# A change to a kernel

A Trainium2 kernel in Tile. Each change is traced through the code before it is run; then its result is given, and at the end why.

## The kernel

This version passes the check below. Parts that the changes do not touch are left out, as marked.

~~~python
from contextlib import ExitStack
import concourse.bass as bass
import concourse.tile as tile
from concourse import mybir
from concourse.masks import make_identity, make_upper_triangular
from concourse._compat import with_exitstack
F32 = mybir.dt.float32
AF = mybir.ActivationFunctionType
ALU = mybir.AluOpType
AX = mybir.AxisListType
PSUM = bass.MemoryType.PSUM
P = 128
B = 2
S = 64
L = S * S
NC = L // P
C = 128
NH = 4
HD = C // NH
GROUP = 4
E1 = 64
FF = 512
E2 = 8
def row_bcast(v: bass.AP, n: int) -> bass.AP:
    return bass.AP(tensor=v.tensor, offset=v.offset, ap=[[0, P], [1, n]])
def column(v: bass.AP) -> bass.AP:
    return v.rearrange("(p o) -> p o", o=1)
class Net:
    def __init__(self, ctx, tc, ins, out):
        self.tc, self.nc = tc, tc.nc
        self.ins, self.out = ins, out
        nc = self.nc
        self.const = ctx.enter_context(tc.tile_pool(name="const", bufs=1))
        self.small = ctx.enter_context(tc.tile_pool(name="small", bufs=4))
        self.x = self.const.tile([P, B * NC, C], F32, tag="x", name="x")
        src = ins["x"].rearrange("b h w c -> (b h w) c").rearrange("(g p) c -> p g c", p=P)
        for g in range(0, B * NC, 8):
            nc.sync.dma_start(out=self.x[:, g : g + 8, :], in_=src[:, g : g + 8, :])
        self.ident = self.const.tile([P, P], F32, tag="ident", name="ident")
        make_identity(nc, self.ident)
        g4 = self.small.tile([P, C // GROUP], F32, tag="g4", name="g4")
        nc.vector.tensor_reduce(
            g4, self.ident.rearrange("p (g k) -> p g k", k=GROUP), AX.X, ALU.add
        )
        self.gmat = self.const.tile([P, C], F32, tag="gmat", name="gmat")
        nc.vector.tensor_scalar(
            self.gmat.rearrange("p (g k) -> p g k", k=GROUP),
            g4.unsqueeze(2).broadcast_to([P, C // GROUP, GROUP]),
            1.0 / GROUP,
            None,
            ALU.mult,
        )
    def load(self, pool, name, shape, src):
        t = pool.tile(shape, F32, tag=name, name=name)
        self.nc.sync.dma_start(out=t, in_=src)
        return t
    def load_T(self, pool, ps, name, src, rows, cols):
        nc = self.nc
        raw = self.small.tile([P, P], F32, tag="rawT", name=f"{name}_raw")
        nc.sync.dma_start(out=raw[:rows, :cols], in_=src)
        pt = ps.tile([P, 512], F32, tag="misc", name=f"{name}_ps")
        nc.tensor.transpose(pt[:cols, :rows], raw[:rows, :cols], self.ident[:rows, :rows])
        t = pool.tile([cols, rows], F32, tag=name, name=name)
        nc.scalar.copy(t, pt[:cols, :rows])
        return t
    def rstd(self, out, var, eps, n):
        nc = self.nc
        v = self.small.tile([P, n], F32, tag=f"rs_v{n}", name="rs_v")
        nc.vector.tensor_scalar(v, var, eps, None, ALU.add)
        s = self.small.tile([P, n], F32, tag=f"rs_s{n}", name="rs_s")
        nc.scalar.activation(s, v, AF.Sqrt)
        r = self.small.tile([P, n], F32, tag=f"rs_r{n}", name="rs_r")
        nc.vector.reciprocal(r, s)
        q = self.small.tile([P, n], F32, tag=f"rs_q{n}", name="rs_q")
        nc.vector.tensor_tensor(q, r, r, ALU.mult)
        nc.vector.tensor_tensor(q, q, v, ALU.mult)
        nc.vector.tensor_scalar(q, q, -0.5, 1.5, ALU.mult, ALU.add)
        nc.vector.tensor_tensor(out, r, q, ALU.mult)
    def group_stats(self, ps, b, xT=None):
        nc = self.nc
        st = self.small.tile([P, NC // 4, 6], F32, tag="gst", name=f"gst{b}")
        for g in range(NC // 4):
            pt = ps.tile([P, 512], F32, tag="misc", name=f"gt{b}_{g}")
            for i in range(4):
                nc.tensor.transpose(
                    pt[:, i * P : (i + 1) * P], self.x[:, b * NC + 4 * g + i, :], self.ident
                )
            nc.vector.bn_stats(st[:, g, :], pt)
            if xT is not None:
                nc.scalar.copy(xT[:, g * 512 : (g + 1) * 512], pt)
        mv = self.small.tile([P, 2], F32, tag="gmv", name=f"gmv{b}")
        nc.vector.bn_aggr(mv, st)
        pm = ps.tile([P, 512], F32, tag="misc", name=f"gpm{b}")
        nc.tensor.matmul(pm[:, 0:1], lhsT=self.gmat, rhs=mv[:, 0:1], start=True, stop=True)
        gm = self.small.tile([P, 1], F32, tag="gm", name=f"gm{b}")
        nc.vector.tensor_copy(gm, pm[:, 0:1])
        d = self.small.tile([P, 1], F32, tag="gd", name=f"gd{b}")
        nc.vector.tensor_tensor(d, mv[:, 0:1], gm, ALU.subtract)
        v = self.small.tile([P, 1], F32, tag="gv", name=f"gv{b}")
        nc.vector.scalar_tensor_tensor(v, d, d, mv[:, 1:2], ALU.mult, ALU.add)
        pv = ps.tile([P, 512], F32, tag="misc", name=f"gpv{b}")
        nc.tensor.matmul(pv[:, 0:1], lhsT=self.gmat, rhs=v, start=True, stop=True)
        gr = self.small.tile([P, 1], F32, tag="gr", name=f"gr{b}")
        self.rstd(gr, pv[:, 0:1], 1e-5, 1)
        return gm, gr
    def ln_stats(self, src, n, eps, tag):
        nc = self.nc
        mv = self.small.tile([P, n, 2], F32, tag=f"lmv{n}", name=f"mv_{tag}")
        for i in range(n):
            st = self.small.tile([P, 6], F32, tag="lst", name=f"st_{tag}{i}")
            nc.vector.bn_stats(st, src[:, i, :])
            nc.vector.bn_aggr(mv[:, i, :], st)
        r = self.small.tile([P, n], F32, tag=f"lr{n}", name=f"r_{tag}")
        self.rstd(r, mv[:, :, 1], eps, n)
        return mv, r
    def normalize(self, out, src, mv, r, i):
        self.nc.vector.tensor_scalar(
            out, src, mv[:, i, 0:1], r[:, i : i + 1], ALU.subtract, ALU.mult
        )
    def ln_T(self, pool, ps, b, xnT, tag, add_back=False):
        nc = self.nc
        mv, r = self.ln_stats(self.x[:, b * NC : (b + 1) * NC, :], NC, 1e-5, f"{tag}{b}")
        for g in range(NC // 4):
            pt = ps.tile([P, 512], F32, tag="misc", name=f"{tag}t{b}_{g}")
            xn = pool.tile([P, 4, C], F32, tag="xn", name=f"{tag}xn{b}_{g}", bufs=2)
# ... lines 126 to 133 left out
    def softmax_rows(self, ap, ps, tag, operands, scale):
        nc = self.nc
        sx = ap.tile([P, L], F32, tag="sx", name=f"sx{tag}", bufs=2)
        mx = self.small.tile([P, 8], F32, tag="mx", name=f"mx{tag}")
        for kb in range(8):
            sc = ps.tile([P, 512], F32, tag="sc", name=f"sc{tag}_{kb}", bufs=3)
# ... lines 140 to 150 left out
        neg = self.small.tile([P, 1], F32, tag="neg", name=f"neg{tag}")
        nc.vector.tensor_reduce(neg, mx, AX.X, ALU.max, negate=True)
        rs = self.small.tile([P, 2], F32, tag="rs", name=f"rs{tag}")
        for h in range(2):
            half = sx[:, h * (L // 2) : (h + 1) * (L // 2)]
            nc.scalar.activation(half, half, AF.Exp, bias=neg, accum_out=rs[:, h : h + 1])
        ri = self.small.tile([P, 1], F32, tag="ri", name=f"ri{tag}", bufs=8)
        nc.vector.tensor_tensor(ri, rs[:, 0:1], rs[:, 1:2], ALU.add)
        nc.vector.reciprocal(ri, ri)
        return sx, ri
    def transposed_probs(self, ap, ps, tag, sx, kb):
        nc = self.nc
        pt = ps.tile([P, 4, P], F32, tag="pt", name=f"pt{tag}_{kb}", bufs=2)
        for i in range(4):
            k0 = kb * 512 + i * P
            nc.tensor.transpose(pt[:, i, :], sx[:, k0 : k0 + P], self.ident)
        pr = ap.tile([P, 4, P], F32, tag="pr", name=f"pr{tag}_{kb}", bufs=3)
        if kb % 2:
            nc.vector.tensor_copy(pr, pt)
        else:
            nc.scalar.copy(pr, pt)
        return pr
    def layer0(self):
        nc, tc, ins = self.nc, self.tc, self.ins
        with ExitStack() as st:
            wp = st.enter_context(tc.tile_pool(name="l0w", bufs=1))
            ap = st.enter_context(tc.tile_pool(name="l0a", bufs=1))
            ps = st.enter_context(tc.tile_pool(name="l0p", bufs=2, space=PSUM))
            w = self.load(wp, "wqkv", [P, 3 * C], ins["L0_conv_w_qkv"])
            phT = self.load_T(wp, ps, "phT", ins["L0_conv_pos_emb_h"], 2 * S - 1, HD)
            pwT = self.load_T(wp, ps, "pwT", ins["L0_conv_pos_emb_w"], 2 * S - 1, HD)
            ka = ap.tile([P, L], F32, tag="ka", name="ka")
            for lo in (0, 32):
                nc.vector.tensor_copy(
                    ka[32:64, lo * S : (lo + 32) * S].rearrange("p (x y) -> p x y", y=S),
                    self.ident[32:64, 32:64].unsqueeze(2).broadcast_to([32, 32, S]),
                )
            nc.vector.tensor_copy(
                ka[64:128, :].rearrange("p (x y) -> p x y", y=S),
                self.ident[64:128, 64:128].unsqueeze(1).broadcast_to([S, S, S]),
            )
            for b in range(B):
                xT = ap.tile([P, L], F32, tag="xT", name=f"l0xT{b}", bufs=2)
                gm, gr = self.group_stats(ps, b, xT)
                nc.vector.tensor_scalar(xT, xT, gm, gr, ALU.subtract, ALU.mult)
                v = ap.tile([P, NC, C], F32, tag="v", name=f"l0v{b}", bufs=2)
                for g in range(NC // 4):
                    pv = ps.tile([P, 4, C], F32, tag="misc", name=f"l0pv{b}_{g}")
                    for i in range(4):
                        nc.tensor.matmul(
                            pv[:, i, :],
                            lhsT=xT[:, (4 * g + i) * P : (4 * g + i + 1) * P],
                            rhs=w[:, 2 * C :],
                            start=True,
                            stop=True,
                        )
                    nc.scalar.copy(v[:, 4 * g : 4 * g + 4, :], pv)
                for h in range(NH):
                    self.l0_head(ap, ps, b, h, xT, w, phT, pwT, ka, v)
    def l0_head(self, ap, ps, b, h, xT, w, phT, pwT, ka, v):
        nc = self.nc
        t = f"l0_{b}_{h}"
        hs = slice(h * HD, (h + 1) * HD)
        qa = ap.tile([P, 2, L], F32, tag="qa", name=f"qa{t}")
        for blk in range(8):
            cols = slice(blk * 512, (blk + 1) * 512)
            pq = ps.tile([P, 512], F32, tag="misc", name=f"pq{t}_{blk}")
            nc.tensor.matmul(pq[:HD], lhsT=w[:, hs], rhs=xT[:, cols], start=True, stop=True)
            nc.scalar.copy(qa[:HD, 0, cols], pq[:HD])
            nc.vector.tensor_copy(qa[:HD, 1, cols], pq[:HD])
            pk = ps.tile([P, 512], F32, tag="misc", name=f"pk{t}_{blk}")
            nc.tensor.matmul(
                pk[:HD],
                lhsT=w[:, C + h * HD : C + (h + 1) * HD],
                rhs=xT[:, cols],
                start=True,
                stop=True,
            )
            nc.scalar.activation(ka[:HD, cols], pk[:HD], AF.Copy, scale=float(HD) ** -0.5)
        for g in range(8):
            pw = ps.tile([P, 8, S], F32, tag="misc", name=f"pw{t}_{g}")
# ... lines 232 to 243 left out
            ph = ps.tile([P, 8, S], F32, tag="misc", name=f"ph{t}_{g}")
# ... lines 245 to 256 left out
        for q4 in range(NC // 4):
            oT = ps.tile([P, 4, P], F32, tag="oT", name=f"oT{t}_{q4}", bufs=1)
# ... lines 259 to 282 left out
            os = ap.tile([HD, 4, P], F32, tag="os", name=f"os{t}_{q4}", bufs=2)
            nc.scalar.copy(os, oT[:HD])
            po = ps.tile([P, 4, HD], F32, tag="misc", name=f"po{t}_{q4}")
# ... lines 286 to 292 left out
    def layer1(self):
        nc, tc, ins = self.nc, self.tc, self.ins
        with ExitStack() as st:
            wp = st.enter_context(tc.tile_pool(name="l1w", bufs=1))
            ps = st.enter_context(tc.tile_pool(name="l1p", bufs=3, space=PSUM))
            big = st.enter_context(tc.tile_pool(name="l1b", bufs=1))
            names = ("l", "r", "lg", "rg", "og")
            wcat = wp.tile([P, 5 * C], F32, tag="wcat", name="wcat")
            bcat = wp.tile([P, 5 * C], F32, tag="bcat", name="bcat")
# ... lines 302 to 312 left out
            xnT = big.tile([P, B * L], F32, tag="a", name="l1xnT")
            with tc.tile_pool(name="l1y", bufs=2) as yp:
                for b in range(B):
                    gm, gr = self.group_stats(ps, b)
                    pb = ps.tile([P, 512], F32, tag="misc", name=f"l1pb{b}")
# ... lines 318 to 325 left out
                    gb = yp.tile([P, 2, C], F32, tag="gb", name=f"l1gb{b}")
                    nc.vector.tensor_copy(gb.rearrange("p i c -> p (i c)"), pb[:, : 2 * C])
                    for g in range(4):
                        ch = b * NC + 8 * g
                        y = yp.tile([P, 8, C], F32, tag="y", name=f"l1y{b}_{g}")
# ... lines 331 to 340 left out
                        for half in range(2):
                            pt = ps.tile([P, 512], F32, tag="misc", name=f"l1pt{b}_{g}_{half}")
# ... lines 343 to 352 left out
            lr = big.tile([P, 2, C, S], F32, tag="lr", name="lr")
            gate = big.tile([P, S, C], F32, tag="gate", name="gate")
            with tc.tile_pool(name="l1t", bufs=3) as tp:
                for j in range(S):
                    rows = xnT[:, j::S]
                    p1 = ps.tile([P, 512], F32, tag="misc", name=f"l1p1_{j}")
                    nc.tensor.matmul(p1, lhsT=rows, rhs=wcat[:, :512], start=True, stop=True)
                    p2 = ps.tile([P, C], F32, tag="og", name=f"l1p2_{j}")
                    nc.tensor.matmul(p2, lhsT=rows, rhs=wcat[:, 512:], start=True, stop=True)
                    t = tp.tile([P, 5 * C], F32, tag="t", name=f"l1t{j}")
# ... lines 363 to 372 left out
            tri = big.tile([P, S, C], F32, tag="a", name="tri")
            for d8 in range(C // 8):
                pt = ps.tile([P, 8, S], F32, tag="misc", name=f"l1tri{d8}")
# ... lines 376 to 392 left out
            yT = big.tile([P, B * S, S], F32, tag="lr", name="l1yT")
            for g in range(S // 8):
# ... lines 395 to 406 left out
                for half in range(2):
                    j0 = 8 * g + 4 * half
                    pt = ps.tile([P, 4, P], F32, tag="misc", name=f"l1yt{g}_{half}")
# ... lines 410 to 415 left out
            for g in range(B * NC // 4):
                pt = ps.tile([P, 4, C], F32, tag="misc", name=f"l1o{g}")
# ... lines 418 to 431 left out
    def layer2_attn(self):
        nc, tc, ins = self.nc, self.tc, self.ins
        pos_w = ins["L2_attn_pos_rev"]
        with ExitStack() as st:
            wp = st.enter_context(tc.tile_pool(name="l2w", bufs=1))
            ap = st.enter_context(tc.tile_pool(name="l2a", bufs=1))
            ps = st.enter_context(tc.tile_pool(name="l2p", bufs=2, space=PSUM))
            flip = wp.tile([P, P], F32, tag="flip", name="flip")
# ... lines 440 to 449 left out
            toe = wp.tile([P, L], F32, tag="toe", name="toe")
            with tc.tile_pool(name="l2r", bufs=1) as rp:
                rev = rp.tile([P, L], F32, tag="rev", name="rev")
# ... lines 453 to 456 left out
                for g in range(L // 512):
                    cols = slice(g * 512, (g + 1) * 512)
                    pf = ps.tile([P, 512], F32, tag="misc", name=f"l2flip{g}")
                    nc.tensor.matmul(pf, lhsT=flip, rhs=rev[:, cols], start=True, stop=True)
                    nc.scalar.copy(toe[:, cols], pf)
            late = wp.tile([P, P], F32, tag="late", name="late")
            nc.vector.tensor_copy(late, toe[:, 0:1].broadcast_to([P, P]))
            tri = wp.tile([P, P], F32, tag="tri", name="tri")
# ... lines 465 to 479 left out
            for b in range(B):
                xnT = ap.tile([P, L], F32, tag="xnT", name=f"l2xnT{b}")
                self.ln_T(ap, ps, b, xnT, "l2", add_back=True)
                qT = ap.tile([P, L], F32, tag="qT", name=f"l2qT{b}")
                kT = ap.tile([P, L], F32, tag="kT", name=f"l2kT{b}")
                v = ap.tile([P, NC, C], F32, tag="v", name=f"l2v{b}")
                for g in range(L // 512):
                    cols = slice(g * 512, (g + 1) * 512)
                    for dst, wt, bt in ((qT, wq, bq), (kT, wk, bk)):
                        pq = ps.tile([P, 512], F32, tag="misc", name=f"l2pq{b}_{g}")
                        nc.tensor.matmul(pq, lhsT=wt, rhs=xnT[:, cols], start=True, stop=True)
                        nc.scalar.activation(dst[:, cols], pq, AF.Silu, bias=bt)
                    pv = ps.tile([P, 4, C], F32, tag="misc", name=f"l2pv{b}_{g}")
                    for i in range(4):
                        n = 4 * g + i
                        nc.tensor.matmul(
                            pv[:, i, :],
                            lhsT=xnT[:, n * P : (n + 1) * P],
                            rhs=wv,
# ... lines 499 to 502 left out
                    nc.vector.tensor_tensor(
                        vs, pv, bv.unsqueeze(1).broadcast_to([P, 4, C]), ALU.add
                    )
                    nc.scalar.activation(vs, vs, AF.Silu)
                suf = ap.tile([P, C], F32, tag="suf", name=f"suf{b}")
                nc.vector.memset(suf, 0.0)
                for qb in range(L // 512 - 1, -1, -1):
                    selfT = self.l2_scores(ap, ps, b, qb, qT, kT, v, tri)
                    pos = self.l2_positions(ps, b, qb, v, toe, late, suf)
                    self.l2_output(ap, ps, b, qb, selfT, pos, xnT, wu, bu, lg, lb, wf, bf)
    def l2_scores(self, ap, ps, b, qb, qT, kT, v, tri):
        nc = self.nc
        nk = 4 * qb + 4
        q0 = qb * 512
        av = ps.tile([P, 512], F32, tag="av", name=f"l2av{b}_{qb}", bufs=1)
        root = float(HD) ** -0.5
        def scores(k):
            off = max(0, k - 4 * qb) * P
            out = []
            for pair in range(2):
                t = f"{b}_{qb}_{k}_{pair}"
                sc = ps.tile([P, 2, 512], F32, tag="sc", name=f"l2sc{t}")
                for i in range(2):
                    h = 2 * pair + i
                    hs = slice(h * HD, (h + 1) * HD)
                    nc.tensor.matmul(
                        sc[:, i, off:],
                        lhsT=kT[hs, k * P : (k + 1) * P],
                        rhs=qT[hs, q0 + off : q0 + 512],
                        start=True,
                        stop=True,
                    )
                es = ap.tile([P, 2, 512], F32, tag="es", name=f"l2es{t}", bufs=6)
                part = es[:, :, off:]
                nc.scalar.activation(part, sc[:, :, off:], AF.Square, scale=root)
                nc.scalar.activation(part, part, AF.Silu)
                if k >= 4 * qb:
                    diag = es[:, :, off : off + P]
                    nc.vector.tensor_tensor(
                        diag, diag, tri.unsqueeze(1).broadcast_to([P, 2, P]), ALU.mult
                    )
                out.append(es)
            return k, off, out
        def values(k, off, out):
            for h in range(NH):
                hs = slice(h * HD, (h + 1) * HD)
                nc.tensor.matmul(
                    av[hs, off:],
                    lhsT=v[:, k, hs],
                    rhs=out[h // 2][:, h % 2, off:],
                    start=(k == 0),
                    stop=(k == nk - 1),
                )
        ahead = scores(0)
        for k in range(1, nk):
            now, ahead = ahead, scores(k)
            values(*now)
        values(*ahead)
        selfT = ap.tile([P, 512], F32, tag="selfT", name=f"l2sT{b}_{qb}", bufs=2)
        nc.vector.tensor_copy(selfT, av)
        return selfT
    def l2_positions(self, ps, b, qb, v, toe, late, suf):
        nc = self.nc
        pos = ps.tile([P, 4, C], F32, tag="pos", name=f"l2pos{b}_{qb}", bufs=1)
        for i in range(3, -1, -1):
            n = 4 * qb + i
            last = n == NC - 1
            for k in range(n + 1):
# ... lines 571 to 577 left out
            if not last:
                nc.tensor.matmul(pos[:, i, :], lhsT=late, rhs=suf, start=False, stop=True)
            nc.vector.tensor_tensor(suf, suf, v[:, n, :], ALU.add)
        return pos
    def l2_output(self, ap, ps, b, qb, selfT, pos, xnT, wu, bu, lg, lb, wf, bf):
        nc = self.nc
        t = f"{b}_{qb}"
        a = ap.tile([P, 4, 2 * C], F32, tag="cat", name=f"l2a{t}", bufs=2)
        nc.vector.tensor_copy(a[:, :, C:], pos)
        pt = ps.tile([P, 4, C], F32, tag="misc", name=f"l2st{t}")
# ... lines 588 to 595 left out
        u = ap.tile([P, 4, 2 * C], F32, tag="u", name=f"l2u{t}")
        for half in range(2):
            pu = ps.tile([P, 2, 2 * C], F32, tag="misc", name=f"l2pu{t}_{half}")
# ... lines 599 to 614 left out
        aT = ap.tile([P, 2, 512], F32, tag="aT", name=f"l2aT{t}")
        for k in range(2):
            pa = ps.tile([P, 4, P], F32, tag="misc", name=f"l2pa{t}_{k}")
# ... lines 618 to 620 left out
        po = ps.tile([P, 4, C], F32, tag="misc", name=f"l2po{t}")
# ... lines 622 to 630 left out
        o = ap.tile([P, 4, C], F32, tag="o", name=f"l2o{t}")
        nc.vector.tensor_tensor(o, po, bf.unsqueeze(1).broadcast_to([P, 4, C]), ALU.add)
        n0 = b * NC + 4 * qb
        xs = self.x[:, n0 : n0 + 4, :].rearrange("p i c -> p (i c)")
# ... lines 635 to 637 left out
    def layer2_ffn(self):
        nc, tc, ins = self.nc, self.tc, self.ins
        EG = 4
        with ExitStack() as st:
            wp = st.enter_context(tc.tile_pool(name="f2w", bufs=1))
            ap = st.enter_context(tc.tile_pool(name="f2a", bufs=1))
            ps = st.enter_context(tc.tile_pool(name="f2p", bufs=3, space=PSUM))
            ws = st.enter_context(tc.tile_pool(name="f2s", bufs=4))
            gwT = self.load_T(wp, ps, "gwT", ins["L2_ffn_gate_w"], E1, C)
            gb = wp.tile([P, 1], F32, tag="gb", name="f2gb")
            b2 = wp.tile([P, C], F32, tag="b2", name="f2b2")
# ... lines 649 to 652 left out
            b1 = wp.tile([E1, FF], F32, tag="b1", name="f2b1")
            nc.sync.dma_start(out=b1, in_=ins["L2_ffn_weight1"][:, C, :])
            b1T = wp.tile([P, FF // P, E1], F32, tag="b1T", name="f2b1T")
            for c in range(FF // P):
                pt = ps.tile([P, 512], F32, tag="misc", name=f"f2b1_{c}")
# ... lines 658 to 661 left out
            xn = ap.tile([P, B * NC, C], F32, tag="xn_all", name="f2xn")
            pr = ap.tile([P, L], F32, tag="pr", name="f2pr")
            for b in range(B):
                rows = slice(b * E1, (b + 1) * E1)
                mv, r = self.ln_stats(self.x[:, b * NC : (b + 1) * NC, :], NC, 1e-5, f"f2{b}")
                for g in range(NC // 4):
                    pt = ps.tile([P, 512], F32, tag="misc", name=f"f2t{b}_{g}")
# ... lines 669 to 675 left out
                    xT = ap.tile([P, 512], F32, tag="xT", name=f"f2xT{b}_{g}", bufs=2)
                    nc.scalar.copy(xT, pt)
                    pl = ps.tile([P, 512], F32, tag="misc", name=f"f2l{b}_{g}")
# ... lines 679 to 682 left out
            neg = self.small.tile([P, 1], F32, tag="neg", name="f2neg")
            nc.vector.tensor_reduce(neg, pr, AX.X, ALU.max, negate=True)
            sm = self.small.tile([P, 1], F32, tag="f2sm", name="f2sm")
# ... lines 686 to 688 left out
            m8 = self.small.tile([P, 8], F32, tag="m8", name="f2m8")
            nc.vector.max(m8, pr)
            rest = ap.tile([P, L], F32, tag="rest", name="f2rest")
            nc.vector.match_replace(out=rest, in_to_replace=m8, in_values=pr, imm_value=0.0)
            nc.vector.tensor_tensor(pr, pr, rest, ALU.subtract)
            prT = ap.tile([P, NC, P], F32, tag="rest", name="f2prT")
            for g in range(NC // 4):
                pt = ps.tile([P, 4, P], F32, tag="misc", name=f"f2prT{g}")
# ... lines 697 to 700 left out
            pool = wp.tile([P, B, E1], F32, tag="pool", name="f2pool")
            for b in range(B):
                pp = ps.tile([P, 512], F32, tag="misc", name=f"f2pp{b}")
# ... lines 704 to 712 left out
            NF = FF // P
            ph = ps.tile([P, E1, NF, B], F32, tag="ph", name="f2ph", bufs=1)
            w1 = ins["L2_ffn_weight1"]
            for g in range(E1 // EG):
                wt = ws.tile([P, EG, FF], F32, tag="w1", name=f"f2w1_{g}")
# ... lines 718 to 729 left out
            hid = wp.tile([P, E1, NF, B], F32, tag="hid", name="f2hid")
# ... lines 731 to 737 left out
            po = ps.tile([P, B, E1], F32, tag="po", name="f2po", bufs=1)
            w2 = ins["L2_ffn_weight2"]
            for g in range(E1 // EG):
                wt = ws.tile([P, EG, NF, C], F32, tag="w2", name=f"f2w2_{g}")
# ... lines 742 to 755 left out
            oT = wp.tile([P, P], F32, tag="oT", name="f2oT")
            nc.scalar.copy(oT, po.rearrange("p b e -> p (b e)"))
            pt = ps.tile([P, 512], F32, tag="misc", name="f2ot")
            nc.tensor.transpose(pt[:, :P], oT, self.ident)
            eo = wp.tile([P, C], F32, tag="eo", name="f2eo")
            nc.vector.tensor_tensor(eo, pt[:, :C], b2, ALU.add)
            for b in range(B):
                rows = slice(b * E1, (b + 1) * E1)
                for g in range(NC // 4):
                    pt = ps.tile([P, 4, C], F32, tag="misc", name=f"f2y{b}_{g}")
# ... lines 766 to 776 left out
    def layer3_attn(self):
        nc, tc, ins = self.nc, self.tc, self.ins
        with ExitStack() as st:
            wp = st.enter_context(tc.tile_pool(name="l3w", bufs=1))
            ap = st.enter_context(tc.tile_pool(name="l3a", bufs=1))
            ps = st.enter_context(tc.tile_pool(name="l3p", bufs=2, space=PSUM))
# ... lines 783 to 788 left out
            for b in range(B):
                xnT = ap.tile([P, L], F32, tag="xnT", name=f"l3xnT{b}")
                self.ln_T(ap, ps, b, xnT, "l3")
                qT = ap.tile([P, L], F32, tag="qT", name=f"l3qT{b}")
                kT = ap.tile([P, L], F32, tag="kT", name=f"l3kT{b}")
                v = ap.tile([P, NC, C], F32, tag="v", name=f"l3v{b}")
                for g in range(L // 512):
                    cols = slice(g * 512, (g + 1) * 512)
                    for dst, wt, bt in ((qT, wqT, bq), (kT, wkT, bk)):
                        pq = ps.tile([P, 512], F32, tag="misc", name=f"l3pq{b}_{g}")
                        nc.tensor.matmul(pq, lhsT=wt, rhs=xnT[:, cols], start=True, stop=True)
                        nc.scalar.activation(dst[:, cols], pq, AF.Identity, bias=bt)
                    pv = ps.tile([P, 4, C], F32, tag="misc", name=f"l3pv{b}_{g}")
# ... lines 802 to 816 left out
                for q in range(NC):
# ... lines 818 to 828 left out
                    o = ps.tile([P, C], F32, tag="oT", name=f"o{t}", bufs=1)
# ... lines 830 to 841 left out
    def layer3_ffn(self):
        nc, tc, ins = self.nc, self.tc, self.ins
        G = B * NC
        with ExitStack() as st:
            wp = st.enter_context(tc.tile_pool(name="f3w", bufs=1))
            ap = st.enter_context(tc.tile_pool(name="f3a", bufs=1))
            ps = st.enter_context(tc.tile_pool(name="f3p", bufs=2, space=PSUM))
# ... lines 849 to 853 left out
            eb = wp.tile([P, 4, C], F32, tag="eb", name="f3eb")
# ... lines 855 to 859 left out
            xnT = ap.tile([P, B, L], F32, tag="xnT", name="f3xnT")
            lg = ap.tile([P, G, E2], F32, tag="lg", name="f3lg")
            pl = ps.tile([P, G, E2], F32, tag="lg", name="f3pl", bufs=1)
# ... lines 863 to 873 left out
            mx = ap.tile([P, G], F32, tag="mx", name="f3mx")
# ... lines 875 to 878 left out
            pe = ap.tile([P, G, E2 + 6], F32, tag="pe", name="f3pe")
            nc.vector.memset(pe, -1.0)
            nc.scalar.activation(pe[:, :, :E2], lg, AF.Exp)
            top = ap.tile([P, G, 8], F32, tag="top", name="f3top")
# ... lines 883 to 885 left out
            rest = ap.tile([P, G, E2 + 6], F32, tag="rest", name="f3rest")
# ... lines 887 to 893 left out
            ri = ap.tile([P, G], F32, tag="ri", name="f3ri")
            nc.vector.tensor_tensor(ri, top[:, :, 0], top[:, :, 1], ALU.add)
            nc.vector.reciprocal(ri, ri)
            wt = ap.tile([P, G, 32], F32, tag="wt", name="f3wt")
# ... lines 898 to 903 left out
            for g4 in range(G // 4):
                pt = ps.tile([P, 512], F32, tag="misc", name=f"f3wT{g4}")
# ... lines 906 to 910 left out
                wT = ap.tile([P, P], F32, tag="wT", name=f"f3wTs{g4}", bufs=2)
                nc.scalar.copy(wT, pt[:, :P])
                pb = ps.tile([P, 4, C], F32, tag="misc", name=f"f3pb{g4}")
# ... lines 914 to 916 left out
                for i in range(4):
                    n = 4 * g4 + i
                    b, k = divmod(n, NC)
                    pe2 = ps.tile([P, E2, C], F32, tag="ex", name=f"f3ex{n}")
# ... lines 921 to 939 left out
STAGES = ("layer0", "layer1", "layer2_attn", "layer2_ffn", "layer3_attn", "layer3_ffn")
@with_exitstack
def kernel_body(ctx: ExitStack, tc: tile.TileContext, ins: dict, out: bass.AP):
    net = Net(ctx, tc, ins, out)
    for stage in STAGES:
        getattr(net, stage)()
_OUT = (B, S, S, C)
def kernel(**inputs):
# ... lines 948 to 954 left out
    at = _np.minimum(L - 1 + P - 1 - _np.arange(L + P - 1), len(pos) - 1)
# ... lines 956 to 958 left out
    for name, a in given.items():
        arrays[f"in_{name}_dram"] = a
        args[name] = nc.dram_tensor(
            f"in_{name}_dram", a.shape, _mybir.dt.from_np(a.dtype), kind="ExternalInput"
        ).ap()
    out = nc.dram_tensor("out_0_dram", _OUT, F32, kind="ExternalOutput").ap()
# ... lines 965 to 969 left out
~~~

## The check

Each version is built for the chip and then run in the instruction-level simulator with its race detector on. The run must end, and the outputs must be finite and agree with the reference within bounds. A version can fail by a data race, a semaphore race, a deadlock, NaN or inf, wrong values, a read of memory that it has not written, or a refusal by the build. The simulator fills memory that was never written with NaN and refuses most reads of bytes that still belong to an earlier tile. Tile gives a tile its slot at its first write; tiles of one tag take their slots in the order in which the code first writes them, while other ready work may be reordered; a deadlock over slots is found when the kernel is built. The race detector takes semaphore waits and drains, with what follows from them, as order. Queue order serves between TensorE's matmuls and transposes, except in the row-tile case below; on another engine it does not order a compute instruction's write after an earlier compute instruction's read, whatever the distance. It also counts as data races, when nothing orders them, two engines on one PSUM bank and 32-partition quadrant, reads included; two matmuls from different row tiles of one tiling mode into one bank and quadrant; and two Pool instructions in which different Q7 cores both read or both write the same 16 partitions, the cores being counted from each operand's start partition. A wait on an engine's compute instruction covers its earlier compute instructions. Most reads of SBUF or PSUM bytes last written under another tensor's name are refused, padding included.

## Change 1, to the kernel above

~~~diff
--- before.py
+++ after.py
@@ -38,7 +38,7 @@
             nc.sync.dma_start(out=self.x[:, g : g + 8, :], in_=src[:, g : g + 8, :])
         self.ident = self.const.tile([P, P], F32, tag="ident", name="ident")
         make_identity(nc, self.ident)
-        g4 = self.small.tile([P, C // GROUP], F32, tag="g4", name="g4")
+        g4 = self.small.tile([P, C // GROUP], F32, tag="g4", name="g4", bufs=1)
         nc.vector.tensor_reduce(
             g4, self.ident.rearrange("p (g k) -> p g k", k=GROUP), AX.X, ALU.add
         )
@@ -56,7 +56,7 @@
         return t
     def load_T(self, pool, ps, name, src, rows, cols):
         nc = self.nc
-        raw = self.small.tile([P, P], F32, tag="rawT", name=f"{name}_raw")
+        raw = self.small.tile([P, P], F32, tag="rawT", name=f"{name}_raw", bufs=2)
         nc.sync.dma_start(out=raw[:rows, :cols], in_=src)
         pt = ps.tile([P, 512], F32, tag="misc", name=f"{name}_ps")
         nc.tensor.transpose(pt[:cols, :rows], raw[:rows, :cols], self.ident[:rows, :rows])
@@ -170,15 +170,296 @@
         else:
             nc.scalar.copy(pr, pt)
         return pr
+    def tops(self, ps, tag, parts):
+        nc = self.nc
+        m = len(parts)
+        mx = self.small.tile([P, m], F32, tag="bmx", name=f"bmx_{tag}")
+        for i, part in enumerate(parts):
+            nc.vector.tensor_reduce(mx[:, i : i + 1], part, AX.X, ALU.max)
+        pt = ps.tile([P, 512], F32, tag="misc", name=f"bpt_{tag}")
+        for i in range(m):
+            nc.tensor.matmul(
+                pt[:1, i * P : (i + 1) * P],
+                lhsT=mx[:, i : i + 1],
+                rhs=self.ident,
+                start=True,
+                stop=True,
+            )
+        top = self.small.tile([1, m], F32, tag="btop", name=f"btop_{tag}")
+        nc.vector.tensor_reduce(
+            top, pt[:1, : m * P].rearrange("o (i p) -> o i p", p=P), AX.X, ALU.max
+        )
+        return top
+    def at_most(self, tag, total, limit):
+        nc = self.nc
+        ok = self.small.tile([1, 1], mybir.dt.int32, tag="bok", name=f"bok_{tag}")
+        nc.vector.tensor_scalar(ok, total, limit, None, ALU.is_le)
+        return nc.values_load(
+            ok[0:1, 0:1],
+            min_val=0,
+            max_val=1,
+            skip_runtime_bounds_check_because="it is a comparison's result",
+        )
     def layer0(self):
         nc, tc, ins = self.nc, self.tc, self.ins
         with ExitStack() as st:
             wp = st.enter_context(tc.tile_pool(name="l0w", bufs=1))
+            w = self.load(wp, "wqkv", [P, 3 * C], ins["L0_conv_w_qkv"])
+            pe = wp.tile([P, 2, 2 * S - 1], F32, tag="pe", name="l0pe")
+            xT = wp.tile([P, B, L], F32, tag="xT", name="l0xT")
+            with (
+                tc.tile_pool(name="l0s", bufs=2) as ap,
+                tc.tile_pool(name="l0sp", bufs=5, space=PSUM) as ps,
+            ):
+                raw = ap.tile([P, 2, HD], F32, tag="raw", name="l0raw")
+                nc.vector.memset(raw, 0.0)
+                for i, n in enumerate("hw"):
+                    nc.sync.dma_start(out=raw[: 2 * S - 1, i, :], in_=ins[f"L0_conv_pos_emb_{n}"])
+                    pt = ps.tile([P, 512], F32, tag="misc", name=f"l0pe{n}")
+                    nc.tensor.transpose(pt[:HD, :P], raw[:, i, :], self.ident)
+                    for lo in (0, 64):
+                        nc.scalar.copy(pe[lo : lo + HD, i, :], pt[:HD, : 2 * S - 1])
+                posq = ap.tile([P, 2, HD], F32, tag="posq", name="l0posq")
+                nc.vector.tensor_tensor(posq, raw, raw, ALU.mult)
+                posn = ap.tile([P, 2], F32, tag="posn", name="l0posn")
+                nc.vector.tensor_reduce(posn, posq, AX.X, ALU.add)
+                head = ap.tile([P, NH], F32, tag="head", name="l0head")
+                nc.vector.tensor_reduce(
+                    head, self.ident.rearrange("p (h d) -> p h d", d=HD), AX.X, ALU.add
+                )
+                norms = ps.tile([P, 2, B * NC, NH], F32, tag="norms", name="l0norms", bufs=1)
+                for b in range(B):
+                    gm, gr = self.group_stats(ps, b, xT[:, b, :])
+                    nc.vector.tensor_scalar(
+                        xT[:, b, :], xT[:, b, :], gm, gr, ALU.subtract, ALU.mult
+                    )
+                    for g in range(NC // 4):
+                        cols = slice(g * 512, (g + 1) * 512)
+                        for j in range(2):
+                            pq = ps.tile([P, 512], F32, tag="misc", name=f"l0n{b}_{g}_{j}")
+                            nc.tensor.matmul(
+                                pq,
+                                lhsT=w[:, j * C : (j + 1) * C],
+                                rhs=xT[:, b, cols],
+                                start=True,
+                                stop=True,
+                            )
+                            sq = ap.tile([P, 512], F32, tag="sq", name=f"l0sq{b}_{g}_{j}")
+                            nc.scalar.activation(sq, pq, AF.Square)
+                            for i in range(4):
+                                nc.tensor.matmul(
+                                    norms[:, j, b * NC + 4 * g + i, :],
+                                    lhsT=sq[:, i * P : (i + 1) * P],
+                                    rhs=head,
+                                    start=True,
+                                    stop=True,
+                                )
+                top = self.tops(
+                    ps,
+                    "l0",
+                    [
+                        norms[:, 0, :, :].rearrange("p n h -> p (n h)"),
+                        norms[:, 1, :, :].rearrange("p n h -> p (n h)"),
+                        posn[:, 0:1],
+                        posn[:, 1:2],
+                    ],
+                )
+                s1 = self.small.tile([1, 1], F32, tag="bs1", name="l0s1")
+                nc.vector.tensor_tensor(s1, top[:, 2:3], top[:, 3:4], ALU.add)
+                nc.vector.tensor_scalar(s1, s1, 4.0, None, ALU.mult)
+                s2 = self.small.tile([1, 1], F32, tag="bs2", name="l0s2")
+                nc.vector.tensor_scalar(s2, top[:, 1:2], 2.0 / HD, None, ALU.mult)
+                nc.vector.tensor_tensor(s1, s1, s2, ALU.add)
+                nc.vector.tensor_tensor(s1, s1, top[:, 0:1], ALU.mult)
+                small = self.at_most("l0", s1, 60.0**2)
+            with tc.If(small > 0) as fits:
+                self.l0_bounded(xT, w, pe)
+            with fits.Else():
+                self.l0_any(xT, w, pe)
+    def l0_values(self, ps, b, xT, w, v, ones=False):
+        nc = self.nc
+        for g in range(NC // 4):
+            pv = ps.tile([P, 4, C], F32, tag="misc", name=f"l0pv{b}_{g}_{ones}")
+            for i in range(4):
+                nc.tensor.matmul(
+                    pv[:, i, :],
+                    lhsT=xT[:, b, (4 * g + i) * P : (4 * g + i + 1) * P],
+                    rhs=w[:, 2 * C :],
+                    start=True,
+                    stop=True,
+                )
+            nc.scalar.copy(
+                v[:, 4 * g : 4 * g + 4, :, :HD],
+                pv.rearrange("p i (h d) -> p i h d", d=HD),
+            )
+    def l0_bounded(self, xT, w, pe):
+        nc, tc = self.nc, self.tc
+        H2 = L // 2
+        with (
+            tc.tile_pool(name="l0bw", bufs=1) as wp,
+            tc.tile_pool(name="l0b", bufs=2) as ap,
+            tc.tile_pool(name="l0bp", bufs=2, space=PSUM) as ps,
+        ):
+            wqk = wp.tile([P, 2, 2, 2, 64], F32, tag="wqk", name="wqk")
+            nc.vector.memset(wqk, 0.0)
+            nc.vector.tensor_copy(
+                wqk[:, :, :, :, :HD].rearrange("p j a h d -> p (j a h) d"),
+                w[:, : 2 * C].rearrange("p (g d) -> p g d", d=HD),
+            )
+            kas = []
+            for i in range(2):
+                ka = wp.tile([P, L], F32, tag=f"ka{i}", name=f"ka{i}")
+                for lo in (32, 96):
+                    for half in range(2):
+                        nc.vector.tensor_copy(
+                            ka[lo : lo + 32, half * H2 : (half + 1) * H2].rearrange(
+                                "p (x y) -> p x y", y=S
+                            ),
+                            self.ident[lo : lo + 32, lo : lo + 32]
+                            .unsqueeze(2)
+                            .broadcast_to([32, 32, S]),
+                        )
+                kas.append(ka)
+            v1 = wp.tile([P, NC, NH, HD + 1], F32, tag="v1", name="l0v1")
+            nc.vector.memset(v1[:, :, :, HD:], 1.0)
+            for b in range(B):
+                self.l0_values(ps, b, xT, w, v1)
+                for pair in range(2):
+                    ka = kas[pair]
+                    for g in range(L // 512):
+                        cols = slice(g * 512, (g + 1) * 512)
+                        pk = ps.tile([P, 512], F32, tag="misc", name=f"l0pk{b}_{pair}_{g}")
+                        nc.tensor.matmul(
+                            pk,
+                            lhsT=wqk[:, 1, pair, :, :].rearrange("p h d -> p (h d)"),
+                            rhs=xT[:, b, cols],
+                            start=True,
+                            stop=True,
+                        )
+                        root = float(HD) ** -0.5
+                        nc.scalar.activation(ka[:HD, cols], pk[:HD], AF.Copy, scale=root)
+                        nc.vector.tensor_scalar(
+                            ka[64 : 64 + HD, cols], pk[64 : 64 + HD], root, None, ALU.mult
+                        )
+                    for half in range(2):
+                        qa, ew = self.l0_queries(ap, ps, b, pair, half, xT, wqk, pe)
+                        for qb in range(4):
+                            self.l0_block(ap, ps, b, pair, half, qb, qa, ew, ka, v1)
+    def l0_queries(self, ap, ps, b, pair, half, xT, wqk, pe):
+        nc = self.nc
+        t = f"{b}_{pair}_{half}"
+        H2 = L // 2
+        qa = ap.tile([P, 2, H2], F32, tag="qa", name=f"l0qa{t}")
+        ew = ap.tile([P, 2, H2], F32, tag="ew", name=f"l0ew{t}")
+        for g in range(H2 // 512):
+            cols = slice(g * 512, (g + 1) * 512)
+            pq = ps.tile([P, 512], F32, tag="misc", name=f"l0pq{t}_{g}")
+            nc.tensor.matmul(
+                pq,
+                lhsT=wqk[:, 0, pair, :, :].rearrange("p h d -> p (h d)"),
+                rhs=xT[:, b, half * H2 + g * 512 : half * H2 + (g + 1) * 512],
+                start=True,
+                stop=True,
+            )
+            nc.scalar.copy(qa[:, 0, cols], pq)
+            nc.vector.tensor_copy(qa[:, 1, cols], pq)
+        for g in range(4):
+            ph = ps.tile([P, 8, S], F32, tag="misc", name=f"l0ph{t}_{g}")
+            for i in range(8):
+                row = 8 * g + i
+                at = S - 1 - (half * (S // 2) + row)
+                for lo in (0, 64):
+                    nc.tensor.matmul(
+                        ph[lo : lo + 64, i, :],
+                        lhsT=pe[lo : lo + HD, 0, at : at + S],
+                        rhs=qa[lo : lo + HD, 0, row * S : (row + 1) * S],
+                        start=True,
+                        stop=True,
+                    )
+            cols = slice(g * 512, (g + 1) * 512)
+            for lo in (0, 64):
+                for kh, copy in ((0, nc.scalar.copy), (1, nc.vector.tensor_copy)):
+                    copy(
+                        qa[lo + 32 : lo + 64, kh, cols].rearrange("p (x y) -> p x y", y=S),
+                        ph[lo + 32 * kh : lo + 32 * kh + 32],
+                    )
+        for g in range(4):
+            pw = ps.tile([P, 16, S // 2], F32, tag="misc", name=f"l0pw{t}_{g}")
+            for i in range(16):
+                y = 16 * g + i
+                for lo in (0, 64):
+                    nc.tensor.matmul(
+                        pw[lo : lo + 64, i, :],
+                        lhsT=pe[lo : lo + HD, 1, S - 1 - y : 2 * S - 1 - y],
+                        rhs=qa[lo : lo + HD, 0, y::S],
+                        start=True,
+                        stop=True,
+                    )
+            for h in range(2):
+                rows = slice(64 * h, 64 * h + 64)
+                dst = ew[rows, h, :].rearrange("p (x y) -> p y x", y=S)
+                nc.scalar.activation(dst[:, 16 * g : 16 * g + 16, :], pw[rows], AF.Exp)
+        nc.sync.dma_start(out=ew[64:128, 0, :], in_=ew[0:64, 0, :])
+        nc.sync.dma_start(out=ew[0:64, 1, :], in_=ew[64:128, 1, :])
+        return qa, ew
+    def l0_block(self, ap, ps, b, pair, half, qb, qa, ew, ka, v1):
+        nc = self.nc
+        t = f"{b}_{pair}_{half}_{qb}"
+        qs = slice(qb * 512, (qb + 1) * 512)
+        o = ps.tile([P, 512], F32, tag="o", name=f"l0o{t}")
+        def scores(k):
+            sc = ps.tile([P, 2, 512], F32, tag="sc", name=f"l0sc{t}_{k}")
+            for h in range(2):
+                rows = slice(64 * h, 64 * h + 64)
+                nc.tensor.matmul(
+                    sc[:, h, :],
+                    lhsT=ka[rows, k * P : (k + 1) * P],
+                    rhs=qa[rows, k // (NC // 2), qs],
+                    start=True,
+                    stop=True,
+                )
+            es = ap.tile([P, 2, 512], F32, tag="es", name=f"l0es{t}_{k}", bufs=3)
+            nc.scalar.activation(es, sc, AF.Exp)
+            nc.vector.tensor_tensor(es, es, ew[:, :, qs], ALU.mult)
+            return k, es
+        def values(k, es):
+            for h in range(2):
+                nc.tensor.matmul(
+                    o[64 * h : 64 * h + HD + 1, :],
+                    lhsT=v1[:, k, 2 * pair + h, :],
+                    rhs=es[:, h, :],
+                    start=(k == 0),
+                    stop=(k == NC - 1),
+                )
+        waiting = [scores(0), scores(1)]
+        for k in range(2, NC):
+            waiting.append(scores(k))
+            values(*waiting.pop(0))
+        for one in waiting:
+            values(*one)
+        os = ap.tile([P, 512], F32, tag="os", name=f"l0os{t}", bufs=1)
+        po = ps.tile([P, 4, 2, HD + 1], F32, tag="misc", name=f"l0po{t}")
+        for h, copy in ((0, nc.scalar.copy), (1, nc.vector.tensor_copy)):
+            rows = slice(64 * h, 64 * h + HD + 1)
+            copy(os[rows], o[rows])
+            for i in range(4):
+                nc.tensor.transpose(
+                    po[:, i, h, :], os[rows, i * P : (i + 1) * P], self.ident[rows, rows]
+                )
+        ri = self.small.tile([P, 4, 2], F32, tag="ri42", name=f"l0ri{t}")
+        nc.vector.reciprocal(ri, po[:, :, :, HD])
+        y = ap.tile([P, 4, 2, HD], F32, tag="y", name=f"l0y{t}", bufs=1)
+        nc.vector.tensor_tensor(
+            y, po[:, :, :, :HD], ri.unsqueeze(3).broadcast_to([P, 4, 2, HD]), ALU.mult
+        )
+        n0 = b * NC + half * (NC // 2) + 4 * qb
+        xs = self.x[:, n0 : n0 + 4, pair * 64 : pair * 64 + 64]
+        nc.gpsimd.tensor_tensor(xs, xs, y.rearrange("p i h d -> p i (h d)"), ALU.add)
+    def l0_any(self, xT, w, pe):
+        nc, tc = self.nc, self.tc
+        with ExitStack() as st:
             ap = st.enter_context(tc.tile_pool(name="l0a", bufs=1))
             ps = st.enter_context(tc.tile_pool(name="l0p", bufs=2, space=PSUM))
-            w = self.load(wp, "wqkv", [P, 3 * C], ins["L0_conv_w_qkv"])
-            phT = self.load_T(wp, ps, "phT", ins["L0_conv_pos_emb_h"], 2 * S - 1, HD)
-            pwT = self.load_T(wp, ps, "pwT", ins["L0_conv_pos_emb_w"], 2 * S - 1, HD)
             ka = ap.tile([P, L], F32, tag="ka", name="ka")
             for lo in (0, 32):
                 nc.vector.tensor_copy(
@@ -190,23 +471,13 @@
                 self.ident[64:128, 64:128].unsqueeze(1).broadcast_to([S, S, S]),
             )
             for b in range(B):
-                xT = ap.tile([P, L], F32, tag="xT", name=f"l0xT{b}", bufs=2)
-                gm, gr = self.group_stats(ps, b, xT)
-                nc.vector.tensor_scalar(xT, xT, gm, gr, ALU.subtract, ALU.mult)
-                v = ap.tile([P, NC, C], F32, tag="v", name=f"l0v{b}", bufs=2)
-                for g in range(NC // 4):
-                    pv = ps.tile([P, 4, C], F32, tag="misc", name=f"l0pv{b}_{g}")
-                    for i in range(4):
-                        nc.tensor.matmul(
-                            pv[:, i, :],
-                            lhsT=xT[:, (4 * g + i) * P : (4 * g + i + 1) * P],
-                            rhs=w[:, 2 * C :],
-                            start=True,
-                            stop=True,
-                        )
-                    nc.scalar.copy(v[:, 4 * g : 4 * g + 4, :], pv)
+                v = ap.tile([P, NC, NH, HD], F32, tag="v", name=f"l0v{b}")
+                self.l0_values(ps, b, xT, w, v)
+                v = v.rearrange("p n h d -> p n (h d)")
                 for h in range(NH):
-                    self.l0_head(ap, ps, b, h, xT, w, phT, pwT, ka, v)
+                    self.l0_head(
+                        ap, ps, b, h, xT[:, b, :], w, pe[:HD, 0, :], pe[:HD, 1, :], ka, v
+                    )
     def l0_head(self, ap, ps, b, h, xT, w, phT, pwT, ka, v):
         nc = self.nc
         t = f"l0_{b}_{h}"
@@ -516,46 +787,47 @@
         q0 = qb * 512
         av = ps.tile([P, 512], F32, tag="av", name=f"l2av{b}_{qb}", bufs=1)
         root = float(HD) ** -0.5
-        def scores(k):
-            off = max(0, k - 4 * qb) * P
-            out = []
-            for pair in range(2):
-                t = f"{b}_{qb}_{k}_{pair}"
-                sc = ps.tile([P, 2, 512], F32, tag="sc", name=f"l2sc{t}")
+        def scores(h, k2):
+            hs = slice(h * HD, (h + 1) * HD)
+            t = f"{b}_{qb}_{h}_{k2}"
+            sc = ps.tile([P, 2, 512], F32, tag="sc", name=f"l2sc{t}")
+            offs = [max(0, k2 + i - 4 * qb) * P for i in range(2)]
+            for i in range(2):
+                k0 = (k2 + i) * P
+                nc.tensor.matmul(
+                    sc[:, i, offs[i] :],
+                    lhsT=kT[hs, k0 : k0 + P],
+                    rhs=qT[hs, q0 + offs[i] : q0 + 512],
+                    start=True,
+                    stop=True,
+                )
+            es = ap.tile([P, 2, 512], F32, tag="es", name=f"l2es{t}", bufs=3)
+            if offs[1] == 0:
+                nc.scalar.activation(es, sc, AF.Square, scale=root)
+                nc.scalar.activation(es, es, AF.Silu)
+            else:
                 for i in range(2):
-                    h = 2 * pair + i
-                    hs = slice(h * HD, (h + 1) * HD)
-                    nc.tensor.matmul(
-                        sc[:, i, off:],
-                        lhsT=kT[hs, k * P : (k + 1) * P],
-                        rhs=qT[hs, q0 + off : q0 + 512],
-                        start=True,
-                        stop=True,
-                    )
-                es = ap.tile([P, 2, 512], F32, tag="es", name=f"l2es{t}", bufs=6)
-                part = es[:, :, off:]
-                nc.scalar.activation(part, sc[:, :, off:], AF.Square, scale=root)
-                nc.scalar.activation(part, part, AF.Silu)
-                if k >= 4 * qb:
-                    diag = es[:, :, off : off + P]
-                    nc.vector.tensor_tensor(
-                        diag, diag, tri.unsqueeze(1).broadcast_to([P, 2, P]), ALU.mult
-                    )
-                out.append(es)
-            return k, off, out
-        def values(k, off, out):
-            for h in range(NH):
-                hs = slice(h * HD, (h + 1) * HD)
+                    part = es[:, i, offs[i] :]
+                    nc.scalar.activation(part, sc[:, i, offs[i] :], AF.Square, scale=root)
+                    nc.scalar.activation(part, part, AF.Silu)
+                    if k2 + i >= 4 * qb:
+                        diag = es[:, i, offs[i] : offs[i] + P]
+                        nc.vector.tensor_tensor(diag, diag, tri, ALU.mult)
+            return h, k2, offs, es
+        def values(h, k2, offs, es):
+            hs = slice(h * HD, (h + 1) * HD)
+            for i in range(2):
                 nc.tensor.matmul(
-                    av[hs, off:],
-                    lhsT=v[:, k, hs],
-                    rhs=out[h // 2][:, h % 2, off:],
-                    start=(k == 0),
-                    stop=(k == nk - 1),
-                )
-        ahead = scores(0)
-        for k in range(1, nk):
-            now, ahead = ahead, scores(k)
+                    av[hs, offs[i] :],
+                    lhsT=v[:, k2 + i, hs],
+                    rhs=es[:, i, offs[i] :],
+                    start=(k2 + i == 0),
+                    stop=(k2 + i == nk - 1),
+                )
+        steps = [(h, k2) for h in range(NH) for k2 in range(0, nk, 2)]
+        ahead = scores(*steps[0])
+        for step in steps[1:]:
+            now, ahead = ahead, scores(*step)
             values(*now)
         values(*ahead)
         selfT = ap.tile([P, 512], F32, tag="selfT", name=f"l2sT{b}_{qb}", bufs=2)
~~~

### Trace

1. The hunks, in order.
- `g4` gets `bufs=1`, `rawT` gets `bufs=2`: slot counts in `small`.
- New `tops` (PSUM `misc`, tags `bmx`, `btop`) and `at_most` (int32 `bok`, `values_load`).
- `layer0`: new `pe` [128,2,127], `xT` [128,2,4096], pools `l0s`, `l0sp` (bufs 5), PSUM `norms`, and `tc.If` choosing `l0_bounded` or `l0_any`.
- New `l0_values`, `l0_bounded`, `l0_queries`, `l0_block`: tags `wqk`, `ka0/1`, `v1`, `qa`, `ew`, `es`, `os`, `y`; PSUM `misc`, `o`, `sc`.
- `l0_any`: the old body, now fed `xT[:, b, :]` and `pe[:HD, i, :]`.
- `l2_scores`: steps become (head, pair of key blocks); `es` bufs 6 to 3.
- `l0_head`, `values_load`, the inputs and parts of `layer2_attn` are not printed.

2. Slot counts. `g4` is one tile. After the change `rawT` is used by `load_T` alone, and each `raw` is released after its transpose. Neither reduction can block.

3. PSUM space, 8 banks. `l0sp`: `misc` 5 banks; `norms` is 2·64·4·4 = 2048 bytes, 1 bank; total 6. `l0bp`: `misc` 2, `o` 2, `sc` [128,2,512] is 2 banks × 2 = 4; total 8. `po` is 4·2·33·4 = 1056 bytes, inside a `misc` bank. `l0sp` has closed before the `If`, so 8 fits exactly.

4. SBUF space per partition in `l0_bounded`, in bytes. `const`: 32768 + 512 + 512. `l0w`: 1536 + about 1024 + 32768. `l0bw`: `wqk` 2048, `ka` 32768, `v1` 32·4·33·4 = 16896. `l0b`: `qa` 32768, `ew` 32768, `es` 12288, `os` 2048, `y` 1024. The sum is 201728. About 212992 is usable, leaving 11 KiB for `small` and padding. The printed `small` tags add roughly 8 KiB with their padding. The total is tight but appears to fit; the unprinted tags keep it from being exact.

5. Unwritten reads in the prologue. `memset(raw, 0.0)` covers partition 127, which the DMA of 127 rows leaves alone. `pe` is written on partitions 0:32 and 64:96, and every read uses `pe[lo : lo + HD]` or `pe[:HD]`. `norms` gets all 2×64 slices. Each matmul has `start=True, stop=True`, which clears bits and leaves earlier data readable. `tops` reads `pt[:1, :512]` with m = 4, all written. This part closes.

6. Which branch runs? The test is q²max·(2·k²max/32 + 4·(h² + w²)) ≤ 3600. After group normalisation each channel has unit variance. With q² and k² maxima near 80, the first term is 80·5 = 400, with room for the position term. `l0_bounded` is the likely branch, though the input scales are not printed. Both branches are built in any case.

7. `l0_bounded` setup. `wqk` is zeroed, then 8 groups of 32 columns are copied. `ka` rows 32:64 and 96:128 come from `ident`; rows 0:32 and 64:96 come from `pk` on every (b, pair). ScalarE reads `pk[:HD]` and VectorE reads `pk[64:96]`, different quadrants. `v1[..., HD:]` is set to 1.0 and `l0_values` fills `:HD`. All 128 rows of `qa[:, 0/1]` are copied from `pq`; the two engines share a bank there, as tracked accesses of one tile that Tile serialises.

8. `ph` matmuls in `l0_queries`. For `lo = 0`: operands on partitions 0:32, output `ph[0:64]`, quadrants 0 and 1. For `lo = 64`: operands on 64:96, output `ph[64:128]`, quadrants 2 and 3. The row tiles differ but the quadrants are disjoint, so the rule on one bank and quadrant is not met. Index `at`: half 0, row 0 gives 63, slice 63:127; half 1, row 31 gives 0, slice 0:64. Both lie inside 127. `pw` has the same partition split; y = 0 gives 63:127, y = 63 gives 0:64. Do consecutive `misc` tiles reuse a bank across row tiles? A reuse waits on the release of the earlier tile, which follows its readers, so it is ordered.

9. `ew`: Exp writes `ew[0:64, 0]` and `ew[64:128, 1]` in full over g = 0..3; the two DMAs fill the opposite halves. `ew[:, :, qs]` is then fully written.

10. `scores` and `values` in `l0_block`. Head 0 (rows 0:64) writes `sc[:, 0, :]`, head 1 (rows 64:128) writes `sc[:, 1, :]`; each is 2048 bytes, so the row tiles land in different banks. `es` has 3 slots: scores 0, 1, 2 are live, `values(0)` runs, then `scores(3)` takes the freed slot. The `sc` matmul of k = 3 needs only the Exp of k = 1, so no cycle forms. `o[0:33]` and `o[64:97]` are two open groups in quadrants 0-1 and 2-3; each `start` clears only its own quadrants.

11. The tail of `l0_block`: `nc.tensor.transpose(po[:, i, h, :], os[rows, i * P : (i + 1) * P], self.ident[rows, rows])`. For h = 0, rows are 0:33, so operands start at partition 0. For h = 1, rows are 64:97, starting at partition 64. The Trainium skill, "TensorE: Matmul & The Clock Gate", states that a transpose is a matmul and that the row tile follows the operands' start partition. Both use 33 rows and 128 output partitions, so the tiling mode is the same and the row tiles differ. `po[:, 0, 0, :]` covers bytes 0:132 and `po[:, 0, 1, :]` bytes 132:264, in one bank on all four quadrants.

12. Does anything order the h = 1 transposes after the h = 0 ones? The h = 0 transposes wait on `nc.scalar.copy(os[0:33], o[0:33])`. The h = 1 transposes wait on `nc.vector.tensor_copy(os[64:97], o[64:97])`, which depends on the `values` matmuls and not on the h = 0 transposes. Between two TensorE writes of one tile, as here, Tile gives queue order only, and the check does not accept queue order across row tiles of one tiling mode in one bank and quadrant. The Trainium skill, "PSUM — Partial Sum Buffer", says different row tiles may not use one bank at once and that software must synchronise them. This is a data race, met in the first block, b = 0, pair = 0, half = 0, qb = 0.

13. Remaining places. The GpSimd add has `xs` and `y` in SBUF, both from partition 0, so each core keeps its partitions. In `l2_scores`, both matmuls of one `sc` tile now use one head. For qb = 0, k2 = 0: offs = [0, 128], and both blocks are masked. For k2 = 4·qb − 2, offs = [0, 0] and neither block is diagonal. `start` falls once per head quadrant of `av`. Two `es` tiles are live against 3 slots. These close.

14. Weighing. A refusal by the build is possible, from the tight SBUF total or the register load, but no printed line shows one. The race of steps 11 and 12 holds on every schedule once `l0_bounded` runs, and step 6 makes that branch likely. The forecast is a PSUM bank conflict between the transposes into `po`, ahead of any wrong value.

Verdict before the run: it fails with a data race (chance of passing: 10 in 100).

### Result

The version failed with a data race.

~~~text
PsumBankConflict: PSUM bank conflict (core 0): PE WRITE(l0po0_0_0_0_1168) and the earlier PE WRITE(l0po0_0_0_0_1168) both use PSUM bank 0, partitions 0-31, and nothing orders them: the earlier instruction is PE instruction #604 and engine PE is only synchronized with PE instructions through #599. PSUM collision: two Tensor Engine matmuls from different row tiles (stationary operands at SBUF partitions 0 and 64, tiling mode 64x128) write the same PSUM bank quadrant (partitions 0-127 and 0-127) without ordering. The PE array runs different row tiles of one tiling mode concurrently; on trn2 this is NRT error 1004 (PSUM_COLLISION) at 4 or more fp32 columns per matmul and silently wrong sums at 1-2 columns.
Prior Instruction I-1173 :  PE Matmult out=[dt.float32@l0po0_0_0_0_1168_set+198:[[264, 128], [1, 33]]] in=[dt.float32@ident_70_set:[[128, 33], [1, 33]], dt.float32@l0os0_0_0_0_1167_set+384:[[512, 33], [1, 128]]] start_tensor_calc=True stop_tensor_calc=True is_transpose=True tile_size=(64, 128) tile_position=(0, 0) 
Current Instruction I-1175 :  PE Matmult wait:S[DVE_49]>=3151 out=[dt.float32@l0po0_0_0_0_1168_set+33:[[264, 128], [1, 33]]] in=[dt.float32@ident_70_set+8256:[[128, 33], [1, 33]], dt.float32@l0os0_0_0_0_1167_set+32768:[[512, 33], [1, 128]]] start_tensor_calc=True stop_tensor_calc=True is_transpose=True tile_size=(64, 128) tile_position=(64, 0) 
~~~

## Trying a fix

Steps 11 and 12 found this: I-1173 and I-1175 are the h = 0 and h = 1 transposes into `l0po0_0_0_0`, tile positions (0, 0) and (64, 0). The first is #604; PE is synchronized only through #599. Each head needs its own PSUM bank.

~~~diff
--- before.py
+++ after.py
@@ -439,18 +439,21 @@
             values(*one)
         os = ap.tile([P, 512], F32, tag="os", name=f"l0os{t}", bufs=1)
-        po = ps.tile([P, 4, 2, HD + 1], F32, tag="misc", name=f"l0po{t}")
+        y = ap.tile([P, 4, 2, HD], F32, tag="y", name=f"l0y{t}", bufs=1)
         for h, copy in ((0, nc.scalar.copy), (1, nc.vector.tensor_copy)):
             rows = slice(64 * h, 64 * h + HD + 1)
             copy(os[rows], o[rows])
+            po = ps.tile([P, 4, HD + 1], F32, tag="misc", name=f"l0po{t}_{h}")
             for i in range(4):
                 nc.tensor.transpose(
-                    po[:, i, h, :], os[rows, i * P : (i + 1) * P], self.ident[rows, rows]
-                )
-        ri = self.small.tile([P, 4, 2], F32, tag="ri42", name=f"l0ri{t}")
-        nc.vector.reciprocal(ri, po[:, :, :, HD])
-        y = ap.tile([P, 4, 2, HD], F32, tag="y", name=f"l0y{t}", bufs=1)
-        nc.vector.tensor_tensor(
-            y, po[:, :, :, :HD], ri.unsqueeze(3).broadcast_to([P, 4, 2, HD]), ALU.mult
-        )
+                    po[:, i, :], os[rows, i * P : (i + 1) * P], self.ident[rows, rows]
+                )
+            ri = self.small.tile([P, 4], F32, tag="ri42", name=f"l0ri{t}_{h}")
+            nc.vector.reciprocal(ri, po[:, :, HD])
+            nc.vector.tensor_tensor(
+                y[:, :, h, :],
+                po[:, :, :HD],
+                ri.unsqueeze(2).broadcast_to([P, 4, HD]),
+                ALU.mult,
+            )
         n0 = b * NC + half * (NC // 2) + 4 * qb
         xs = self.x[:, n0 : n0 + 4, pair * 64 : pair * 64 + 64]
~~~

Each head's `po` now fills one `misc` slot, a bank of its own while live; reuse waits for the VectorE readers, hence for the earlier transposes. PSUM stays at 8 banks and `ri42` does not grow. Two `misc` slots serve both heads, and each is released inside its own iteration, so no cycle appears. Both halves of `y` are written before the GpSimd add. What remains is a fault hidden later in the run, in `layer2_attn` or in the values. Chance of passing: 77 in 100.

The patched version passed the check.

The pass confirms that separate `po` tiles remove the conflict and that the build accepts two `po` tiles per block on the two `misc` slots; the patched version was not run on a chip. It cures the fault and keeps the change, giving up the one reciprocal and multiply over both heads and the free `misc` slot beside `po`. "Each head needs its own PSUM bank" is too strong: an order between the heads' transposes would also serve.

## Why change 1 failed

The rule that decides it: TensorE matmuls, transposes included, from different row tiles of one tiling mode may not write one PSUM bank and quadrant unless something orders them, and TensorE's queue does not. It is the check's, and agrees with the Trainium skill, "PSUM — Partial Sum Buffer". At 33 fp32 columns per write, an overlap on a chip raises error 1004 (not run).

Before the change, `l0_head` kept one head in `os`, a tile of `HD` rows, so row tiles 0 and 64 could not meet there; what reads `os` is in the left-out lines 286 to 292.

The trace in hindsight. Steps 11 and 12 decided it and hold, down to the first block. The printed code contradicts one clause of step 6: `gmat` averages over `GROUP = 4` channels, so each group of four channels, not each channel, has unit variance after the normalisation. The branch forecast held all the same. Step 1 lists `l0_head` as not printed, but only parts of it are left out. The SBUF sum recounts to 201728. Step 6 rested on guessed input scales, and step 4 on unprinted `small` tags. The run settles both: the build accepted the space and the register load, and `l0_bounded` ran. The trace named no second fault; the `ph`, `pw` and `sc` matmuls it closed stand unchanged in the patched version, which passes.

To carry over. When a change feeds matmuls or transposes operands at different SBUF start partitions, check whether outputs from different row tiles of one tiling mode share a PSUM bank and quadrant with nothing to order them. Queue order on TensorE does not separate them.
